# A change to a kernel

A Trainium2 kernel in raw Bass. Each change is traced through the code before it is run; then its result is given, and at the end why.

## The inputs

From the reference program:

~~~python
kernel_name = 'mk_early_fusion_embed_d1_tok_img768_r4_b86a06'
~~~

The reference program's inputs, by name, type and shape:

~~~text
x: float32 [8, 3, 112, 112]
x_txt: int32 [8, 512]
L0_tok_W_proj: float32 [192, 768]
L0_tok_b_proj: float32 [192]
L0_tok_gamma: float32 [192]
L0_tok_beta: float32 [192]
L0_txt_emb: float32 [8000, 192]
L0_txt_Wq: float32 [4, 192, 192]
L0_txt_bq: float32 [4, 192]
L0_txt_Wk: float32 [4, 192, 192]
L0_txt_bk: float32 [4, 192]
L0_txt_Wv: float32 [4, 192, 192]
L0_txt_bv: float32 [4, 192]
L0_txt_Wo: float32 [4, 192, 192]
L0_txt_bo: float32 [4, 192]
L0_txt_g1: float32 [4, 192]
L0_txt_bn1: float32 [4, 192]
L0_txt_W1: float32 [4, 192, 768]
L0_txt_bw1: float32 [4, 768]
L0_txt_W2: float32 [4, 768, 192]
L0_txt_bw2: float32 [4, 192]
L0_txt_g2: float32 [4, 192]
L0_txt_bn2: float32 [4, 192]
L0_attn_W_qkv: float32 [2304, 192]
L0_attn_scale: float32 [12]
L0_attn_W_out: float32 [192, 768]
L0_attn_b_out: float32 [192]
L0_ffn_gate_w: float32 [192, 8]
L0_ffn_w_up: float32 [8, 192, 768]
L0_ffn_b_up: float32 [8, 768]
L0_ffn_w_down: float32 [8, 768, 192]
L0_ffn_b_down: float32 [8, 192]
~~~

## The kernel

This version passes the check below. Parts that the changes do not touch are left out, as marked.

~~~python
import numpy as np
import concourse.bass as bass
from concourse import mybir
from contextlib import ExitStack
F32 = mybir.dt.float32
F32R = mybir.dt.float32r
BF16 = mybir.dt.bfloat16
I32 = mybir.dt.int32
U32 = mybir.dt.uint32
ALU = mybir.AluOpType
ACT = mybir.ActivationFunctionType
AX = mybir.AxisListType.X
B, IMG, TXT, D = 8, 49, 512, 192
N = IMG + TXT
P = 128
KC = 96
EPS = 1e-5
LAYERS, H1, DK = 4, 12, 16
FF = 768
H2, DH = 12, 64
EXPERTS = 8
VOCAB = 8000
BIG = 987654321.0
BASE = 16
# ... lines 25 to 29 left out
def embed_phase(nc, dram, tokens):
    TILES = B * TXT // P
# ... lines 32 to 34 left out
        sb = lambda n, s, d=F32: ctx.enter_context(nc.sbuf_tensor(n, s, d))
        sem = lambda n: ctx.enter_context(nc.semaphore(n))
        ids = sb("ids", [P, TILES], I32)
# ... lines 38 to 44 left out
        rows = sb("tok_rows", [P, 3, D])
# ... lines 46 to 54 left out
        ids_in, loaded, gathered, mm, dve, pool, stored = (
            sem(n) for n in ("ids_in", "tok_loaded", "gathered", "tok_mm", "tok_dve", "tok_pool", "tok_stored"))
        tick = sem("tok_tick")
        block = ctx.enter_context(nc.Block())
# ... lines 59 to 75 left out
        def _(g):
            g.wait_ge(dve, 4)
            for i in range(TILES):
                g.indirect_dma_start(words[:, i, :], None, dram["emb"],
                                     bass.IndirectOffsetOnAxis(ap=idu[:, i:i + 1], axis=0)).then_inc(gathered, 16)
            g.wait_ge(dve, 4 + 3 * IT)
            nc.gpsimd.memset(half[:, :], -0.5).then_inc(pool, 1)
            g.wait_ge(pool, 1)
            rsqrt_steps(nc, g, tick, rstd[0:98, :], mv[0:98, :, 1], var_eps[0:98, :], half[0:98, :], pool, 2)
            g.wait_ge(gathered, 16 * TILES)
            g.wait_ge(loaded, 64)
            for i in range(4):
                v = words[:, :, :].rearrange("p (b i) d -> p i b d", i=4)[:, i, :, :]
                nc.gpsimd.tensor_tensor(v, v, pos[:, i:i + 1, :].to_broadcast([P, B, D]), ALU.add).then_inc(pool, 1)
        @block.tensor
        def _(pe):
            pe.wait_ge(loaded, 64)
            for i in range(IT):
                for k in range(KT):
                    last = nc.tensor.matmul(ps[i][0:98, 0:D], patches[:, k, 98 * i:98 * i + 98], wproj[:, k, :],
                                            start=(k == 0), stop=(k == KT - 1))
                last.then_inc(mm, 1)
# ... lines 98 to 123 left out
RING = 3
def spread(main, side):
    out, done = [], 0
    for i, step in enumerate(main):
        out.append(step)
        due = len(side) * (i + 1) // len(main)
        out, done = out + side[done:due], due
    return out
class Counts:
    def __init__(self, steps, jobs, on_act, on_dve, start=None, first_job=0):
        self.steps, self.on_dve, self.first_job = steps, on_dve, first_job
        number = lambda kinds: {s: n for n, s in enumerate(x for x in steps if x[0] in kinds)}
        self.jobs = number(jobs)
# ... lines 137 to 142 left out
    def value(self, turn, name, step, turns_back=0):
        fixed = self.start[name] + self.tables[name][step] + 1 - turns_back * self.total(name)
        return turn * self.total(name) + fixed if self.looped else fixed
    looped = False
    def buffer(self, step):
        return (self.jobs[step] + self.first_job) % RING
    def freed(self, turn, step):
        j, order = self.jobs[step], list(self.jobs)
        if j < RING and not self.looped:
            return None
        before = order[j - RING]
        name = "dve" if before[0] in self.on_dve else "act"
        return name, self.value(turn, name, before, turns_back=1 if j < RING else 0)
class Region:
    def __init__(self, stage, past, steps, base, turn0, free, looped=False):
        self.stage, self.names, added = stage, stage.names, stage.added
        self.steps, self.turn0, self.looped, self.base, self.skip = steps, turn0, looped, base, len(past)
        every = self.every = past + steps
        self.where, self.sums = {}, {n: [0] for n in self.names}
        for i, step in enumerate(every):
# ... lines 163 to 165 left out
        free, used, opened, self.buffer, self.before = list(free), {}, {}, {}, {}
        self.free_at_start = None
        for i, step in enumerate(every):
# ... lines 169 to 185 left out
    def reached(self, it, name, i):
        fixed = self.base[name] + self.sums[name][i + 1] - self.sums[name][self.skip]
        return it * self.total(name) + fixed if self.looped else fixed
    def done(self, it, name, step, now):
        before = [i for i in self.where.get(step, []) if i < now + self.skip]
        return self.reached(it, name, before[-1]) if before else None
    def freed(self, it, now):
        i = self.before.get(now)
        if i is None:
            return None
        name = "dve" if self.every[i][0] in self.stage.on_dve else "act"
        return name, self.reached(it, name, i)
# ... lines 198 to 200 left out
ON_DVE = ("qk", "v", "max", "nt", "wo", "ft", "f2")
PARTS = {"v": 2, "wo": 2, "f1": 2, "f2": 4}
GROUP = 2
def half_steps(s, without=""):
# ... lines 205 to 215 left out
        step = next(left[k])
# ... lines 217 to 228 left out
    return step[0] not in PARTS or step[-1] == PARTS[step[0]] - 1
def first_part(step):
    return step[0] not in PARTS or step[-1] == 0
# ... lines 232 to 236 left out
def added(name, step):
    kind = step[0]
    if name == "pool":
        if kind == "split":
            return 4 if step[1] == "both" else 2
        return {"tx": 3, "wo": 2, "f2": 2, "res": 1, "ln": 3 if kind == "ln" and step[2] == 1 else 2}.get(kind, 0) * last_part(step)
    if name == "ln":
        return {"nt": 1, "wo": 8, "f2": 8, "ln": 4}.get(kind, 0) * last_part(step)
    return int(kind in {"mm": JOBS + ("pv",), "act": ON_ACT, "dve": ON_DVE}[name] and last_part(step))
class Encoder:
    names, on_dve = ("mm", "act", "dve", "ln", "pool"), ON_DVE
    added = staticmethod(added)
    @staticmethod
    def job(step):
        return None if step[0] not in JOBS else step[:-1] if step[0] in PARTS else step
    closes = staticmethod(last_part)
def encoder_phase(nc, dram, tokens):
# ... lines 254 to 264 left out
    with ExitStack() as ctx:
        sb = lambda n, s, d=F32: ctx.enter_context(nc.sbuf_tensor(n, s, d))
        sem = lambda n: ctx.enter_context(nc.semaphore(n))
        two = lambda n, s, d=F32: [sb(f"{n}{i}", s, d) for i in range(2)]
        ident = sb("ident", [P, P])
        raw = {"wqk": sb("wqk", [P, 2, 2 * D]), "w1": sb("w1", [P, 2, FF])}
        wqk, w1 = ([sb(f"{n}_{part}", raw[n].shape, F32R) for part in ("hi", "lo")] for n in ("wqk", "w1"))
# ... lines 272 to 277 left out
        rows = sb("enc_rows", [P, 6, D])
        h_in = two("h_in", [P, 4, D])
# ... lines 280 to 307 left out
        ring = [ctx.enter_context(nc.psum_tensor(f"ring{i}", [P, 2, 512], F32)) for i in range(RING)]
        acc = [ctx.enter_context(nc.psum_tensor(f"acc{i}", [P, 512], F32)) for i in range(2)]
        qk_dram = [nc.dram_tensor(f"qk_scratch{s}", [2, 2 * D, TXT], F32, kind="Internal").ap() for s in range(2)]
        fixed_in, mm, act, dve, ln, pool = (sem(n) for n in ("fixed_in", "mm", "act", "dve", "ln", "pool"))
# ... lines 312 to 314 left out
        h_loaded, res_in, spilled, max_in, stored = ([sem(f"{n}{s}") for s in range(2)] for n in
                                                     ("h_loaded", "res_in", "spilled", "max_in", "stored"))
        stacked = [[sem(f"stacked{s}_{g}") for g in range(3)] for s in range(2)]
        ones_set, tick = sem("ones_set"), sem("tick")
        h_dram = tokens[0:B * N, :].rearrange("(b n) d -> b n d", n=N)[:, IMG:N, :].rearrange(
            "b (i p) d -> b p i d", p=P)
        sems = {"mm": mm, "act": act, "dve": dve, "ln": ln, "pool": pool}
# ... lines 322 to 328 left out
        block = ctx.enter_context(nc.Block())
# ... lines 330 to 522 left out
                def link(ins):
                    at[0] += 1
                    ins.then_inc(ln, 1)
                    v.wait_ge(ln, ln_value())
# ... lines 527 to 719 left out
            def store(R, it, s, batch, now):
                await_step(sp, R, it, "pool", ("ln", s, 2), now)
                sp.sem_inc(tick, 1)
                sp.dma_start(h_dram[batch], h_out[:, :, :]).then_inc(stored[s], 16)
# ... lines 724 to 821 left out
TILES = [(i, min(P, N - P * i)) for i in range((N + P - 1) // P)]
# ... lines 823 to 829 left out
def batch_steps(without=""):
# ... lines 831 to 844 left out
    steps = [(k, next(left[k])) for k in A_ORDER]
    ahead = lambda x: x[0] in ("t", "ln") or x in (("lse", 0), ("maxt", 0)) or (
        x[0] in ("max", "sum") and x[1] < GH) or (x[0] == "qk" and x[2] < GH)
# ... lines 848 to 854 left out
class Attention:
    names, on_dve = ("mm", "act", "dve", "pool"), ("qk", "v", "maxt", "wo")
    on_pe = ("t", "qk", "v", "max", "maxt", "exp", "wo")
    @staticmethod
    def job(step):
        return ("max",) + step[1:] if step[0] == "sum" else step if step[0] in Attention.on_pe else None
    @staticmethod
    def closes(step):
        return step[0] != "max"
    @staticmethod
    def added(name, step):
        kind = step[0]
        if name == "pool":
            return int(kind == "exp" and step[1] % 2 == 1)
        if name == "act" and kind == "qk":
            return 2
        return int(kind in {"mm": Attention.on_pe + ("pv",), "act": ("t", "sum", "lse", "maxt", "exp"),
                            "dve": ("qk", "v", "max", "lse", "maxt", "take", "wo")}[name])
def flat(buf):
    return buf[:, :, :].rearrange("p a b -> p (a b)")[:, 512 - 2 * P:1024]
# ... lines 875 to 881 stand in the diff
    R_SECOND = Region(Attention, A_AHEAD + A_FIRST, A_BODY, R_FIRST.end(), 1, range(RING))
    R_LOOP = Region(Attention, A_BODY, A_BODY, R_SECOND.end(), 2, R_SECOND.free_at_start, looped=True)
# ... lines 884 to 888 left out
    with ExitStack() as ctx:
        sb = lambda n, s, d=F32: ctx.enter_context(nc.sbuf_tensor(n, s, d))
        sem = lambda n: ctx.enter_context(nc.semaphore("a_" + n))
        ident = sb("a_ident", [P, P])
# ... lines 893 to 901 left out
        xT = xT_and_shift[0:KC, :, :]
# ... lines 903 to 919 left out
        ring = [ctx.enter_context(nc.psum_tensor(f"a_ring{i}", [P, 2, 512], F32)) for i in range(RING)]
        acc = ctx.enter_context(nc.psum_tensor("a_acc", [P, 2, 512], F32))
        fixed_in, ready, loaded, loaded_again, mm, act, dve, ln, pool, stored = (sem(n) for n in (
# ... lines 923 to 929 stand in the diff
        def await_step(engine, R, it, name, step, now):
            value = R.done(it, name, step, now)
            if value is not None:
                engine.wait_ge(sems[name], value)
        def next_batch(R, h):
            return 1 if h < GH else 0
        block = ctx.enter_context(nc.Block())
        @block.sync
        def _(sp):
# ... lines 939 to 983 left out
            for dst, src in ((ident[:, :], dram["ident"]), (wqk[:, :, :], dram["a_wqk"]), (wv[:, :, :], dram["a_wv"]),
                             (wo[:, :, :], dram["a_wo"]), (b_out[:, :, :], dram["a_bout"].partition_broadcast(P)),
                             (scales[:, :], dram["a_scale"].partition_broadcast(P))):
                sp.dma_start(dst, src).then_inc(fixed_in, 16)
# ... lines 988 to 991 left out
            with sp.Fori(0, LOOPS) as it:
                steps(R_LOOP, it)
# ... lines 994 to 999 stand in the diff
                sp.wait_ge(placed[p], 48 * B)
        @block.gpsimd
# ... lines 1002 to 1126 left out
        def _(sc):
            def steps(R, it):
                for now, step in enumerate(R.steps):
# ... lines 1130 to 1157 left out
                    elif kind == "maxt":
                        g = step[1]
                        if g or R is not R_AHEAD:
                            sc.wait_ge(max_in[(g - 1) % GROUPS], per_batch(R, it, 32, 32))
                        nc.scalar.activation(shift_hi, flat(buf)[0:GH, 0:N], ACT.Copy).then_inc(act, 1)
                    elif kind == "exp":
                        h, i = step[1:]
                        r = TILES[i][1]
                        if h % 2 == 0:
# ... lines 1167 to 1172 stand in the diff
                steps(R, 0)
            with sc.Fori(0, LOOPS) as it:
# ... lines 1175 to 1261 left out
            for R in (R_FINAL, R_CLOSE):
                steps(R, 0)
# ... lines 1264 to 1273 stand in the diff
    assert turns * GT == T_ALL
    with ExitStack() as ctx:
        sb = lambda n, s, d=F32: ctx.enter_context(nc.sbuf_tensor(n, s, d))
# ... lines 1277 to 1283 stand in the diff
        logits = sb("r_logits", [P, GT, EXPERTS])
        stats = sb("r_stats", [P, GT, 6])
        mv = sb("r_mv", [P, GT, 2])
        rstd = sb("r_rstd", [P, GT])
        var_eps = sb("r_var_eps", [P, GT])
# ... lines 1289 to 1305 stand in the diff
                sp.dma_start(h[:, :, :], rows(fused, it)).then_inc(loaded, 16)
                sp.wait_ge(ln, it * (3 * GT) + (BASE + 3 * GT))
                sp.dma_start(rows(normed, it), xn[:, :, :]).then_inc(kept, 16)
# ... lines 1309 to 1315 stand in the diff
            with g.Fori(0, turns) as it:
                g.wait_ge(ln, it * (3 * GT) + (BASE + 2 * GT))
                rsqrt_steps(nc, g, tick, rstd[:, :], mv[:, :, 1], var_eps[:, :], half[:, :], rst, it * 2 + 1)
        @block.tensor
        def _(pe):
            pe.wait_ge(fixed_in, 32)
            with pe.Fori(0, turns) as it:
# ... lines 1323 to 1328 left out
                pe.wait_ge(xt_done, it + (BASE + 1))
                pe.wait_ge(lg_done, it + BASE)
                for i in range(GT):
                    for c in range(2):
                        last = nc.tensor.matmul(ps_g[:, EXPERTS * i:EXPERTS * i + EXPERTS], xT[:, c, P * i:P * i + P],
                                                gate_w[:, c, :], start=(c == 0), stop=(c == 1))
# ... lines 1335 to 1349 stand in the diff
                v.wait_ge(loaded, it * 16 + 16)
                for i in range(GT):
                    nc.vector.bn_stats(stats[:, i, :], h[:, i, :]).then_inc(ln, 1)
                v.wait_ge(ln, it * (3 * GT) + (BASE + GT))
# ... lines 1354 to 1356 left out
                v.wait_ge(rst, it * 2 + 2)
                v.wait_ge(kept, it * 32 + BASE)
                for i in range(GT):
                    nc.vector.tensor_scalar(xn[:, i, :], h[:, i, :], mv[:, i, 0:1], rstd[:, i:i + 1],
# ... lines 1361 to 1367 stand in the diff
        sem = lambda n: ctx.enter_context(nc.semaphore("p_" + n))
        logits = sb("p_logits", [P, T, E])
# ... lines 1370 to 1373 left out
        over = sb("p_over", [P, T, E, E])
# ... lines 1375 to 1378 left out
        before = sb("p_before", [P, P])
        ones = sb("p_ones", [P, P])
        run = [sb(f"p_run{k}", [P, T, E]) for k in range(2)]
        place = sb("p_place", [P, T, E])
        prod = [sb(f"p_prod{k}", [P, T, E]) for k in range(2)]
        slot_f = sb("p_slot_f", [P, 2, T])
        levels = sb("p_levels", [P, MOST])
        numbers = sb("p_numbers", [P, NBLOCKS])
        lane = sb("p_lane", [P, 1])
# ... lines 1388 to 1390 left out
        cum = sb("p_cum", [P, E, E])
        ends = sb("p_ends", [P, E])
# ... lines 1393 to 1404 stand in the diff
        def _(v):
            at = [0]
            def link(ins, name=None):
                at[0] += 1
                ins.then_inc(done, 1)
                v.wait_ge(done, at[0])
                if name:
                    progress[name] = at[0]
            tt = nc.vector.tensor_tensor
# ... lines 1414 to 1420 stand in the diff
            v.wait_ge(exp_done, 1)
            link(nc.vector.tensor_reduce(total[:, :], ex[:, :, :], AX, ALU.add))
            link(nc.vector.reciprocal(total[:, :], total[:, :]))
            link(tt(pr[:, :, :], ex[:, :, :], per_tile(total), ALU.mult))
            for e in range(E):
                mine = lambda n: pr[:, :, e:e + 1].to_broadcast([P, T, n])
                if e:
                    ins = tt(over[:, :, e, 0:e], pr[:, :, 0:e], mine(e), ALU.is_ge)
                if e < E - 1:
                    ins = tt(over[:, :, e, e + 1:E], pr[:, :, e + 1:E], mine(E - 1 - e), ALU.is_gt)
            link(ins)
            link(nc.vector.tensor_reduce(rank[:, :, :], over[:, :, :, :], AX, ALU.add))
            for k in range(2):
                ins = nc.vector.tensor_scalar(is_k[k][:, :, :], rank[:, :, :], float(k), None, ALU.is_equal)
            link(ins)
            for k in range(2):
                ins = tt(is_k[k][:, :, :], is_k[k][:, :, :], per_tile(valid), ALU.mult)
            link(ins)
            link(tt(sel[:, :, :], is_k[0][:, :, :], is_k[1][:, :, :], ALU.add), "selected")
            for k in range(2):
# ... lines 1441 to 1447 stand in the diff
            a, d = 0, 1
            while d < T:
# ... lines 1450 to 1463 left out
            for k in range(2):
                ins = tt(prod[k][:, :, :], is_k[k][:, :, :], place[:, :, :], ALU.mult)
            link(ins)
            for k in range(2):
                ins = nc.vector.tensor_reduce(slot_f[:, k, :], prod[k][:, :, :], AX, ALU.add)
            link(ins)
            link(nc.vector.tensor_copy(slot[:, :, :], slot_f[:, :, :]), "slots")
# ... lines 1471 to 1481 stand in the diff
            for dst, src in ((valid[:, :], dram["valid"]), (before[:, :], dram["before"]), (lane[:, :], dram["lane"]),
                             (levels[:, :], dram["levels"].partition_broadcast(P)),
# ... lines 1484 to 1493 stand in the diff
            nc.scalar.activation(ex[:, :, :], logits[:, :, :], ACT.Exp).then_inc(exp_done, 1)
        @block.tensor
        def _(pe):
            pe.wait_ge(fixed_in, 96)
            pe.wait_ge(done, progress["selected"])
            rhs = sel[:, :, :].rearrange("p t e -> p (t e)")
            nc.tensor.matmul(ps[0][:, 0:T * E], before[:, :], rhs, start=True, stop=True)
# ... lines 1501 to 1711 stand in the diff
    a = {k: np.asarray(v) for k, v in inputs.items()}
# ... lines 1713 to 1727 left out
    chunks = lambda w: w.reshape(w.shape[:-2] + (2, KC, w.shape[-1])).swapaxes(-3, -2)
# ... lines 1729 to 1758 left out
    arrays, dram = {}, {}
    for name, value in laid.items():
        arrays[f"in_{name}"] = con(value)
        dram[name] = nc.dram_tensor(f"in_{name}", value.shape, mybir.dt.from_np(value.dtype), kind="ExternalInput").ap()
# ... lines 1763 to 1766 left out
~~~

## The check

Each version is built for the chip and then run in the instruction-level simulator with its race detector on. The run must end, and the outputs must be finite and agree with the reference within bounds. A version can fail by a data race, a semaphore race, a deadlock, NaN or inf, wrong values, a read of memory that it has not written, or a refusal by the build. The simulator fills memory that was never written with NaN and refuses most reads of bytes that still belong to an earlier tile.

## Change 1, to the kernel above

~~~diff
--- before.py
+++ after.py
@@ -875,7 +875,7 @@
 def rows_of(t, b):
     v = t[0:t.shape[0] // N * N, :].rearrange("(b n) d -> b n d", n=N)
     return (v[:, 0:4 * P, :].rearrange("b (i p) d -> b p i d", p=P)[b], v[:, 4 * P:N, :][b])
-def attention_phase(nc, dram, tokens, fused):
+def attention_phase(nc, dram, tokens, fused, table):
     start = {n: BASE for n in Attention.names}
     R_AHEAD = Region(Attention, [], A_AHEAD, start, -1, range(RING))
     R_FIRST = Region(Attention, A_AHEAD, A_FIRST, R_AHEAD.end(), 0, range(RING))
@@ -923,7 +923,7 @@
             "fixed_in", "ready", "loaded", "loaded_again", "mm", "act", "dve", "ln", "pool", "stored"))
         placed = [sem(f"placed{p}") for p in range(PAIRS)]
         max_in = [sem(f"max_in{g}") for g in range(GROUPS)]
-        rst, pool_res, tick = sem("rst"), sem("pool_res"), sem("tick")
+        rst, pool_res, tick, made = sem("rst"), sem("pool_res"), sem("tick"), sem("made")
         sems = {"mm": mm, "act": act, "dve": dve, "pool": pool}
         def per_batch(R, it, each, more):
             return it * each + (R.turn0 * each + more)
@@ -994,6 +994,7 @@
             for R in (R_FINAL, R_CLOSE):
                 steps(R, 0)
             sp.wait_ge(stored, 32 * B + BASE)
+            sp.wait_ge(made, 16 * 7)
             for g in range(GROUPS):
                 sp.wait_ge(max_in[g], 32 * B)
             for p in range(PAIRS):
@@ -1167,6 +1168,14 @@
                             await_step(sc, R, it, "mm", ("pv", (h // 2 - 1) % PAIRS, i), now)
                         nc.scalar.activation(probs[i][0:r, h % 2, :], flat(buf)[0:r, 0:N], ACT.Exp).then_inc(act, 1)
             sc.sem_inc(act, BASE)
+            rows = table[:, :].rearrange("(e p) c -> p e c", p=P)
+            up = dram["wup_rows"].rearrange("(e k) (c f) -> c k e f", e=EXPERTS, c=2)
+            for dst, src in ((rows[0:KC, :, 0:FF], up[0]), (rows[KC:P, :, 0:FF], up[1, 0:P - KC]),
+                             (rows[0:D - P, :, FF:2 * FF], up[1, P - KC:KC]), (rows[D - P:P, :, FF:2 * FF], up[1, P - KC:KC]),
+                             (rows[:, :, WDOWN:BDOWN], dram["wdown_rows"].rearrange("(e p) c -> p e c", p=P)),
+                             (rows[:, :, BDOWN:BUP], dram["bdown"].partition_broadcast(P)),
+                             (rows[:, :, BUP:ROW], dram["bup_rows"].rearrange("(e p) c -> p e c", p=P))):
+                sc.dma_start(dst, src).then_inc(made, 16)
             sc.wait_ge(fixed_in, 96)
             sc.wait_ge(ready, 5)
             for R in (R_AHEAD, R_FIRST, R_SECOND):
@@ -1264,10 +1273,12 @@
 T_ALL = (B * N + P - 1) // P
 R_LAST = B * N - P * (T_ALL - 1)
 GT = 12
-BLOCK = 2 * P
+BLOCK = 4 * P
 NBLOCKS = (2 * B * N + EXPERTS * (BLOCK - 1)) // BLOCK
-PLACES = 4
-NBLOCKS += -NBLOCKS % PLACES
+XW = 208
+TABLES, XS = 4, 2
+WDOWN, BDOWN, BUP = 2 * FF, 2 * FF + 6 * D, 2 * FF + 7 * D
+ROW = BUP + 6
 MOST = (B * N + BLOCK - 1) // BLOCK
 def route_phase(nc, dram, fused, normed, logits_dram, slots_in):
     turns = T_ALL // GT
@@ -1277,7 +1288,8 @@
         sem = lambda n: ctx.enter_context(nc.semaphore("r_" + n))
         ident = sb("r_ident", [P, P])
         gate_w = sb("r_gate_w", [KC, 2, EXPERTS])
-        zeros = sb("r_zeros", [P, 1, D])
+        zeros = sb("r_zeros", [P, 4, XW])
+        lane = sb("r_lane", [P, 1])
         h = sb("r_h", [P, GT, D])
         xn = sb("r_xn", [P, GT, D])
         xT = sb("r_xT", [KC, 2, GT * P])
@@ -1289,17 +1301,18 @@
         half = sb("r_half", [P, GT])
         ps_t = ctx.enter_context(nc.psum_tensor("r_ps_t", [P, 2, GT * P], F32))
         ps_g = ctx.enter_context(nc.psum_tensor("r_ps_g", [P, 512], F32))
-        fixed_in, zeroed, padded, filled, loaded, ln, rst, mm_t, mm_g, xt_done, lg_done, kept, tick = (
-            sem(n) for n in ("fixed_in", "zeroed", "padded", "filled", "loaded", "ln", "rst", "mm_t", "mm_g", "xt", "lg",
+        fixed_in, lane_in, zeroed, padded, filled, loaded, ln, rst, mm_t, mm_g, xt_done, lg_done, kept, tick = (
+            sem(n) for n in ("fixed_in", "lane_in", "zeroed", "padded", "filled", "loaded", "ln", "rst", "mm_t", "mm_g", "xt", "lg",
                              "kept", "tick"))
-        rows = lambda t, k: t[:, :].rearrange("(g i p) d -> g p i d", p=P, i=GT)[k]
+        rows = lambda t, k: t[0:P * T_ALL, :].rearrange("(g i p) d -> g p i d", p=P, i=GT)[k]
         block = ctx.enter_context(nc.Block())
         @block.sync
         def _(sp):
             sp.dma_start(ident[:, :], dram["ident"]).then_inc(fixed_in, 16)
             sp.dma_start(gate_w[:, :, :], dram["gate_w"]).then_inc(fixed_in, 16)
+            sp.dma_start(lane[:, :], dram["lane"]).then_inc(lane_in, 16)
             sp.wait_ge(zeroed, 1)
-            sp.dma_start(fused[B * N:P * T_ALL, :], zeros[0:P - R_LAST, 0, :]).then_inc(padded, 16)
+            sp.dma_start(fused[B * N:B * N + BLOCK, :].rearrange("(p i) d -> p i d", i=4), zeros[:, :, 0:D]).then_inc(padded, 16)
             sp.wait_ge(padded, 16)
             with sp.Fori(0, turns) as it:
                 sp.wait_ge(ln, it * (3 * GT) + BASE)
@@ -1309,7 +1322,7 @@
                 sp.wait_ge(lg_done, it + (BASE + 1))
                 sp.dma_start(rows(logits_dram, it), logits[:, :, :]).then_inc(kept, 16)
             sp.wait_ge(kept, 32 * turns + BASE)
-            sp.wait_ge(filled, 16)
+            sp.wait_ge(filled, 16 * NBLOCKS)
         @block.gpsimd
         def _(g):
             nc.gpsimd.memset(half[:, :], -0.5)
@@ -1335,15 +1348,20 @@
                 last.then_inc(mm_g, 1)
         @block.scalar
         def _(sc):
-            sc.wait_ge(zeroed, 1)
-            sc.dma_start(slots_in[:, :].rearrange("(p n) d -> p n d", p=P),
-                         zeros[:, :, :].to_broadcast([P, NBLOCKS * BLOCK // P, D])).then_inc(filled, 16)
+            sc.wait_ge(zeroed, 2)
+            for n in range(NBLOCKS):
+                sc.dma_start(slots_in[n * BLOCK:(n + 1) * BLOCK, :].rearrange("(p i) d -> p i d", i=4), zeros[:, :, :]).then_inc(filled, 16)
             with sc.Fori(0, turns) as it:
                 sc.wait_ge(mm_t, it + 1)
                 nc.scalar.activation(xT[:, :, :], ps_t[0:KC, :, :], ACT.Copy).then_inc(xt_done, 1)
         @block.vector
         def _(v):
             nc.vector.memset(zeros[:, :, :], 0.0).then_inc(zeroed, 1)
+            v.wait_ge(zeroed, 1)
+            v.wait_ge(lane_in, 16)
+            for i in range(4):
+                ins = nc.vector.tensor_scalar(zeros[:, i, D:D + 1], lane[:, :], 4.0, float(B * N + i), ALU.mult, ALU.add)
+            ins.then_inc(zeroed, 1)
             for s in (ln, xt_done, lg_done, kept):
                 v.sem_inc(s, BASE)
             with v.Fori(0, turns) as it:
@@ -1361,7 +1379,7 @@
                                             ALU.subtract, ALU.mult).then_inc(ln, 1)
                 v.wait_ge(mm_g, it + 1)
                 nc.vector.tensor_copy(logits[:, :, :].rearrange("p i e -> p (i e)"), ps_g[:, 0:GT * EXPERTS]).then_inc(lg_done, 1)
-def place_phase(nc, dram, logits_dram, normed, slots_in, expert_rows, weight, slot):
+def place_phase(nc, dram, logits_dram, normed, slots_in, which):
     E, T = EXPERTS, T_ALL
     with ExitStack() as ctx:
         sb = lambda n, s, d=F32: ctx.enter_context(nc.sbuf_tensor(n, s, d))
@@ -1393,12 +1411,12 @@
         base = sb("p_base", [P, E])
         past = sb("p_past", [P, NBLOCKS, E])
         owner = sb("p_owner", [P, NBLOCKS])
-        rows_f = sb("p_rows_f", [P, 3, NBLOCKS])
-        rows_i = sb("p_rows_i", [P, NBLOCKS, 3], U32)
-        xn = sb("p_xn", [P, T, D])
+        slot = sb("p_slot", [P, 2, T], U32)
+        token = sb("p_token", [P, T])
+        xn = [sb(f"p_xn{k}", [P, T, XW]) for k in range(2)]
         ps = [ctx.enter_context(nc.psum_tensor(f"p_ps{k}", [P, 512], F32)) for k in range(2)]
-        fixed_in, lg_in, xn_in, done, exp_done, mm, kept, scattered = (
-            sem(n) for n in ("fixed_in", "lg_in", "xn_in", "done", "exp", "mm", "kept", "scattered"))
+        fixed_in, lg_in, xn_in, done, exp_done, mm, scattered = (
+            sem(n) for n in ("fixed_in", "lg_in", "xn_in", "done", "exp", "mm", "scattered"))
         block = ctx.enter_context(nc.Block())
         progress = {}
         @block.vector
@@ -1414,7 +1432,12 @@
             per_tile = lambda t: t[:, :].rearrange("p (i a) -> p i a", a=1).to_broadcast([P, T, E])
             nc.vector.memset(ones[:, :], 1.0)
             nc.vector.memset(over[:, :, :, :], 0.0)
+            for k in range(2):
+                ins = nc.vector.memset(xn[k][:, :, D + 2:XW], 0.0)
+            link(ins)
             v.wait_ge(fixed_in, 96)
+            link(nc.vector.tensor_scalar(token[:, 0:NBLOCKS], numbers[:, :], float(P), lane[:, 0:1], ALU.mult, ALU.add))
+            link(nc.vector.tensor_scalar(token[:, NBLOCKS:T], token[:, 0:T - NBLOCKS], float(P * NBLOCKS), None, ALU.add))
             v.wait_ge(lg_in, 16)
             link(nc.vector.tensor_reduce(top[:, :], logits[:, :, :], AX, ALU.max))
             link(tt(logits[:, :, :], logits[:, :, :], per_tile(top), ALU.subtract), "shifted")
@@ -1441,7 +1464,8 @@
                 ins = tt(prod[k][:, :, :], is_k[k][:, :, :], pr[:, :, :], ALU.mult)
             link(ins)
             for k in range(2):
-                ins = nc.vector.tensor_reduce(weight[:, k, :], prod[k][:, :, :], AX, ALU.add)
+                nc.vector.tensor_copy(xn[k][:, :, D], token[:, :])
+                ins = nc.vector.tensor_reduce(xn[k][:, :, D + 1], prod[k][:, :, :], AX, ALU.add)
             link(ins)
             v.wait_ge(mm, 1)
             link(nc.vector.tensor_copy(run[0][:, :, :].rearrange("p t e -> p (t e)"), ps[1][:, 0:T * E]))
@@ -1471,11 +1495,8 @@
             link(tt(past[:, :, :], ends[:, :].rearrange("p (a e) -> p a e", a=1).to_broadcast([P, NBLOCKS, E]),
                     numbers[:, :].rearrange("p (n a) -> p n a", a=1).to_broadcast([P, NBLOCKS, E]), ALU.is_le))
             link(nc.vector.tensor_reduce(owner[:, :], past[:, :, :], AX, ALU.add))
-            link(nc.vector.tensor_scalar(rows_f[:, 2, :], owner[:, :], float(E - 1), None, ALU.min))
-            for k, per in enumerate((KC, P)):
-                ins = nc.vector.tensor_scalar(rows_f[:, k, :], rows_f[:, 2, :], float(per), lane[:, 0:1], ALU.mult, ALU.add)
-            link(ins)
-            link(nc.vector.tensor_copy(rows_i[:, :, :].rearrange("p n k -> p k n"), rows_f[:, :, :]), "rows")
+            link(nc.vector.tensor_scalar(owner[:, :], owner[:, :], float(E - 1), float(P), ALU.min, ALU.mult))
+            link(nc.vector.tensor_scalar(which[:, :], owner[:, :], lane[:, 0:1], None, ALU.add))
         @block.sync
         def _(sp):
             sp.dma_start(logits[:, :, :], logits_dram[:, :].rearrange("(t p) e -> p t e", p=P)).then_inc(lg_in, 16)
@@ -1484,10 +1505,8 @@
                              (numbers[:, :], dram["numbers"].partition_broadcast(P)),
                              (upto[:, :, :], dram["upto"].partition_broadcast(P))):
                 sp.dma_start(dst, src).then_inc(fixed_in, 16)
-            sp.dma_start(xn[:, :, :], normed[:, :].rearrange("(t p) d -> p t d", p=P)).then_inc(xn_in, 16)
-            sp.wait_ge(done, progress["rows"])
-            sp.dma_start(expert_rows[:, :].rearrange("(n p) k -> p n k", p=P), rows_i[:, :, :]).then_inc(kept, 16)
-            sp.wait_ge(kept, 16)
+            for k in range(2):
+                sp.dma_start(xn[k][:, :, 0:D], normed[:, :].rearrange("(t p) d -> p t d", p=P)).then_inc(xn_in, 16)
         @block.scalar
         def _(sc):
             sc.wait_ge(done, progress["shifted"])
@@ -1501,211 +1520,186 @@
             nc.tensor.matmul(ps[1][:, 0:T * E], ones[:, :], rhs, start=True, stop=True).then_inc(mm, 1)
         @block.gpsimd
         def _(g):
-            g.wait_ge(xn_in, 16)
+            g.wait_ge(xn_in, 32)
             g.wait_ge(done, progress["slots"])
             for i in range(T):
                 r = P if i < T - 1 else R_LAST
                 for k in range(2):
                     g.indirect_dma_start(slots_in, bass.IndirectOffsetOnAxis(ap=slot[0:r, k, i:i + 1], axis=0),
-                                         xn[0:r, i, :], None).then_inc(scattered, 16)
+                                         xn[k][0:r, i, :], None).then_inc(scattered, 16)
             g.wait_ge(scattered, 32 * T)
-def block_steps():
-    out = [("t", 0)]
-    for b in range(PLACES):
-        out += [("up", b, m) for m in range(4)]
-        out += [("t", b + 1)] if b + 1 < PLACES else []
-        out += [("up", b, 4), ("up", b, 5)]
-        out += [("down", b, 0), ("down", b, 1)]
-    return out
-def blocks_phase(nc, dram, slots_in, slots_out, expert_rows):
-    C = Counts(block_steps(), ("t", "up", "down"), ("up",), ("t", "down"))
-    C.looped = True
-    assert len(C.jobs) % RING == 0 and NBLOCKS % PLACES == 0
-    turns = NBLOCKS // PLACES
+BUFFERS = 8
+def blocks_steps():
+    ahead = lambda n: [("hi", n, 0), ("hi", n, 1), ("lo", n, 0), ("lo", n, 1), ("t", n, 0), ("t", n, 1)]
+    out = ahead(0)
+    for n in range(NBLOCKS):
+        turn = [("up", n, 0), ("hi", n + 1, 0), ("up", n, 1), ("down", n - 1, 0), ("t", n + 1, 0), ("up", n, 2), ("hi", n + 1, 1),
+                ("lo", n + 1, 0), ("t", n + 1, 1), ("up", n, 3), ("down", n - 1, 1), ("lo", n + 1, 1), ("up", n, 4), ("up", n, 5)]
+        out += [x for x in turn if 0 <= x[1] < NBLOCKS]
+    return out + [("down", NBLOCKS - 1, 0), ("down", NBLOCKS - 1, 1)]
+class Blocks:
+    names, on_dve = ("mm", "act", "dve"), ("t", "down")
+    @staticmethod
+    def job(step):
+        return step if step[0] in ("t", "up", "down") else None
+    @staticmethod
+    def closes(step):
+        return True
+    @staticmethod
+    def added(name, step):
+        return {"mm": {"t": 1, "up": 1, "down": 1}, "act": {"up": 1, "hi": 1}, "dve": {"t": 2, "down": 2, "lo": 1}}[name].get(step[0], 0)
+def blocks_phase(nc, dram, table_dram, slots_in, fused, which, out_dram):
+    R = Region(Blocks, [], blocks_steps(), {n: 0 for n in Blocks.names}, 0, range(BUFFERS))
+    LAST = len(R.steps)
+    reached = lambda name, step: R.done(0, name, step, LAST)
     with ExitStack() as ctx:
         sb = lambda n, s, d=F32: ctx.enter_context(nc.sbuf_tensor(n, s, d))
-        each = lambda n, s, d=F32: [sb(f"m_{n}{b}", s, d) for b in range(PLACES)]
+        each = lambda k, n, s, d=F32: [sb(f"m_{n}{b}", s, d) for b in range(k)]
         sem = lambda n: ctx.enter_context(nc.semaphore("m_" + n))
+        LOW = D - P
         ident = sb("m_ident", [P, P])
-        which = each("which", [P, 3], U32)
-        wup = each("wup", [KC, 2, FF])
-        wdown = each("wdown", [P, 6, D])
-        bup = each("bup", [P, 6])
-        bdown = each("bdown", [P, D])
-        x = each("x", [P, 2, D])
-        xT = each("xT", [KC, 2, BLOCK])
-        hid = each("hid", [P, 6, BLOCK])
-        y = each("y", [P, 2, D])
-        ring = [ctx.enter_context(nc.psum_tensor(f"m_ring{i}", [P, 2, 512], F32)) for i in range(RING)]
-        fixed_in, mm, act, dve, tick = (sem(n) for n in ("fixed_in", "mm", "act", "dve", "tick"))
-        which_in, gathered, x_in, stored = ([sem(f"{n}{b}") for b in range(PLACES)] for n in ("which_in", "gathered", "x_in", "stored"))
-        sems = {"mm": mm, "act": act, "dve": dve}
+        table = each(TABLES, "table", [P, ROW])
+        w_hi = each(2, "wup_hi", [P, 2, FF], F32R)
+        w_lo = each(2, "wup_lo", [P, 2, FF], F32R)
+        x = each(XS, "x", [P, 4, XW])
+        ids = sb("m_ids", [P, NBLOCKS, 4], U32)
+        part = sb("m_part", [P, NBLOCKS, 4])
+        x_hi = each(2, "x_hi", [P, 2, BLOCK], F32R)
+        x_lo = each(2, "x_lo", [P, BLOCK], F32R)
+        hid = each(2, "hid", [P, 6, BLOCK])
+        y = each(2, "y", [P, 4, D])
+        ring = [ctx.enter_context(nc.psum_tensor(f"m_ring{i}", [P, 512], F32)) for i in range(BUFFERS)]
+        fixed_in, mm, act, dve, stored = (sem(n) for n in ("fixed_in", "mm", "act", "dve", "stored"))
+        scattered = [sem(f"scattered{k}") for k in range(2)]
+        gathered, x_in = [sem(f"gathered{b}") for b in range(TABLES)], [sem(f"x_in{b}") for b in range(XS)]
+        sems = {"act": act, "dve": dve}
         block = ctx.enter_context(nc.Block())
-        of_block = lambda t, n: t[:, :].rearrange("(n i p) d -> n p i d", p=P, i=2)[n]
         @block.sync
         def _(sp):
             sp.dma_start(ident[:, :], dram["ident"]).then_inc(fixed_in, 16)
-            with sp.Fori(0, turns) as it:
-                for b in range(PLACES):
-                    sp.wait_ge(dve, C.value(it, "dve", ("down", b, 1), turns_back=1))
-                    sp.sem_inc(tick, 1)
-                    sp.dma_start(which[b][:, :], expert_rows[:, :].rearrange("(n p) k -> n p k", p=P)[it * PLACES + b]).then_inc(which_in[b], 16)
-                    sp.dma_start(x[b][:, :, :], of_block(slots_in, it * PLACES + b)).then_inc(x_in[b], 16)
+            for n in range(NBLOCKS):
+                if n >= XS:
+                    sp.wait_ge(dve, reached("dve", ("t", n - XS, 1)))
+                rows = slots_in[n * BLOCK:(n + 1) * BLOCK, :].rearrange("(p i) d -> p i d", i=4)
+                sp.dma_start(x[n % XS][:, :, :], rows).then_inc(x_in[n % XS], 16)
+            for s in (0, 1):
+                sp.wait_ge(scattered[s], 64 * ((NBLOCKS + 1 - s) // 2))
+            flat = lambda t: t.rearrange("r d -> (r d)").rearrange("(p f) -> p f", p=P)
+            sp.dma_start(flat(out_dram[0:B * N, :]), flat(fused[0:B * N, :])).then_inc(stored, 16)
+            sp.wait_ge(stored, 16)
         @block.gpsimd
         def _(g):
-            with g.Fori(0, turns) as it:
-                for b in range(PLACES):
-                    g.wait_ge(which_in[b], it * 16 + 16)
-                    g.wait_ge(dve, C.value(it, "dve", ("down", b, 1), turns_back=1))
-                    g.sem_inc(tick, 1)
-                    for dst, table, k, r in ((wup[b][:, :, :].rearrange("p c f -> p (c f)"), "wup_rows", 0, KC),
-                                             (wdown[b][:, :, :].rearrange("p k d -> p (k d)"), "wdown_rows", 1, P),
-                                             (bup[b][:, :], "bup_rows", 1, P), (bdown[b][:, :], "bdown", 2, P)):
-                        g.indirect_dma_start(dst, None, dram[table],
-                                             bass.IndirectOffsetOnAxis(ap=which[b][0:r, k:k + 1], axis=0)).then_inc(gathered[b], 16)
+            def gather(n):
+                g.indirect_dma_start(table[n % TABLES][:, :], None, table_dram,
+                                     bass.IndirectOffsetOnAxis(ap=which[:, n:n + 1], axis=0)).then_inc(gathered[n % TABLES], 16)
+            for n in range(TABLES):
+                gather(n)
+            for n in range(NBLOCKS):
+                for j in range(2):
+                    g.wait_ge(dve, reached("dve", ("down", n, j)))
+                    if n and j == 0:
+                        g.wait_ge(scattered[(n - 1) % 2], 64 * ((n + 1) // 2))
+                    for i in (2 * j, 2 * j + 1):
+                        g.indirect_dma_start(fused, bass.IndirectOffsetOnAxis(ap=ids[:, n, i:i + 1], axis=0),
+                                             y[n % 2][:, i, :], None, compute_op=ALU.add).then_inc(scattered[n % 2], 16)
+                if n + TABLES < NBLOCKS:
+                    gather(n + TABLES)
+            for s in (0, 1):
+                g.wait_ge(scattered[s], 64 * ((NBLOCKS + 1 - s) // 2))
         @block.tensor
         def _(pe):
             pe.wait_ge(fixed_in, 16)
-            with pe.Fori(0, turns) as it:
-                for step in C.steps:
-                    kind, b = step[0], step[1]
-                    buf = ring[C.buffer(step)]
-                    name, value = C.freed(it, step)
-                    pe.wait_ge(sems[name], value)
-                    if kind == "t":
-                        pe.wait_ge(x_in[b], it * 16 + 16)
-                        for c in range(2):
-                            for i in range(2):
-                                last = nc.tensor.transpose(buf[0:KC, 0, BLOCK * c + P * i:BLOCK * c + P * i + P],
-                                                           x[b][:, i, KC * c:KC * c + KC], ident[:, :])
-                    elif kind == "up":
-                        m = step[2]
-                        if m == 0:
-                            pe.wait_ge(gathered[b], it * 64 + 64)
-                            pe.wait_ge(dve, C.value(it, "dve", ("t", b)))
-                        for c in range(2):
-                            last = nc.tensor.matmul(buf[:, 0, 0:BLOCK], wup[b][:, c, P * m:P * m + P], xT[b][:, c, :],
-                                                    start=(c == 0), stop=(c == 1))
-                    else:
-                        i = step[2]
-                        if i == 0:
-                            pe.wait_ge(act, C.value(it, "act", ("up", b, 5)))
+            for now, step in enumerate(R.steps):
+                kind, n, m = step
+                if kind not in ("t", "up", "down"):
+                    continue
+                buf = ring[R.buffer[now]]
+                freed = R.freed(0, now)
+                if freed:
+                    pe.wait_ge(sems[freed[0]], freed[1])
+                if kind == "t":
+                    pe.wait_ge(x_in[n % XS], 16 * (n // XS) + 16)
+                    k, cols = ((P, slice(0, P)), (LOW, slice(P, D)))[m]
+                    for i in range(4):
+                        last = nc.tensor.transpose(buf[0:k, P * i:P * i + P], x[n % XS][:, i, cols], ident[:, :])
+                elif kind == "up":
+                    if m == 0:
+                        pe.wait_ge(act, reached("act", ("hi", n, 1)))
+                        pe.wait_ge(dve, max(reached("dve", ("lo", n, 1)), reached("dve", ("t", n, 1))))
+                    f, hi, lo, xh, xl = slice(P * m, P * m + P), w_hi[n % 2], w_lo[n % 2], x_hi[n % 2], x_lo[n % 2]
+                    for i, (w, v) in enumerate(((hi[:, 0, f], xh[:, 0, :]), (hi[:, 0, f], xl[:, :]), (lo[:, 0, f], xh[:, 0, :]),
+                                                (hi[:, 1, f], xh[:, 1, :]), (lo[0:LOW, 1, f], xh[0:LOW, 1, :]))):
+                        last = nc.tensor.matmul(buf[:, 0:BLOCK], w, v, start=(i == 0), stop=(i == 4))
+                else:
+                    if m == 0:
+                        pe.wait_ge(act, reached("act", ("up", n, 5)))
+                    for i in (2 * m, 2 * m + 1):
                         for k in range(6):
-                            last = nc.tensor.matmul(buf[:, 0, 0:D], hid[b][:, k, P * i:P * i + P], wdown[b][:, k, :],
+                            last = nc.tensor.matmul(buf[:, D * (i % 2):D * (i % 2) + D], hid[n % 2][:, k, P * i:P * i + P],
+                                                    table[n % TABLES][:, WDOWN + D * k:WDOWN + D * k + D],
                                                     start=(k == 0), stop=(k == 5))
-                    last.then_inc(mm, 1)
+                last.then_inc(mm, 1)
         @block.scalar
         def _(sc):
-            def store(it, b):
-                sc.wait_ge(dve, C.value(it, "dve", ("down", b, 1)))
-                sc.sem_inc(tick, 1)
-                sc.dma_start(of_block(slots_out, it * PLACES + b), y[b][:, :, :]).then_inc(stored[b], 16)
-            sc.sem_inc(act, BASE)
-            with sc.Fori(0, turns) as it:
-                for step in C.steps:
-                    kind, b = step[0], step[1]
-                    if kind != "up":
-                        continue
-                    buf = ring[C.buffer(step)]
-                    sc.wait_ge(mm, C.value(it, "mm", step))
-                    m = step[2]
+            for now, step in enumerate(R.steps):
+                kind, n, m = step
+                if kind == "hi":
                     if m == 0:
-                        sc.wait_ge(gathered[b], it * 64 + 64)
-                    nc.scalar.activation(hid[b][:, m, :], buf[:, 0, 0:BLOCK], ACT.Gelu, bias=bup[b][:, m:m + 1]).then_inc(act, 1)
-                    if m == 5 and b:
-                        store(it, b - 1)
-                store(it, PLACES - 1)
-            for b in range(PLACES):
-                sc.wait_ge(stored[b], turns * 16 + BASE)
+                        sc.wait_ge(gathered[n % TABLES], 16 * (n // TABLES) + 16)
+                    nc.scalar.activation(w_hi[n % 2][:, m, :], table[n % TABLES][:, FF * m:FF * m + FF], ACT.Copy).then_inc(act, 1)
+                elif kind == "up":
+                    sc.wait_ge(mm, reached("mm", step))
+                    nc.scalar.activation(hid[n % 2][:, m, :], ring[R.buffer[now]][:, 0:BLOCK], ACT.Gelu,
+                                         bias=table[n % TABLES][:, BUP + m:BUP + m + 1]).then_inc(act, 1)
         @block.vector
         def _(v):
-            for s in (mm, dve, *stored):
-                v.sem_inc(s, BASE)
-            with v.Fori(0, turns) as it:
-                for step in C.steps:
-                    if step[0] == "up":
-                        continue
-                    b, buf = step[1], ring[C.buffer(step)]
-                    if step[0] == "t":
-                        v.wait_ge(mm, C.value(it, "mm", step))
-                        nc.vector.tensor_copy(xT[b][:, :, :].rearrange("p c n -> p (c n)"), buf[0:KC, 0, :]).then_inc(dve, 1)
-                        continue
-                    i = step[2]
-                    if i == 0:
-                        v.wait_ge(stored[b], it * 16 + BASE)
-                        v.wait_ge(gathered[b], it * 64 + 64)
-                    v.wait_ge(mm, C.value(it, "mm", step))
-                    nc.vector.tensor_tensor(y[b][:, i, :], buf[:, 0, 0:D], bdown[b][:, :], ALU.add).then_inc(dve, 1)
-def combine_phase(nc, fused, slots_out, weight, slot, out_dram):
-    T, CH = T_ALL, 6
-    chunks = T // CH
-    with ExitStack() as ctx:
-        sb = lambda n, s, d=F32: ctx.enter_context(nc.sbuf_tensor(n, s, d))
-        sem = lambda n: ctx.enter_context(nc.semaphore("c_" + n))
-        h = sb("c_h", [P, T, D])
-        got = [sb(f"c_got{k}", [P, T, D]) for k in range(2)]
-        h_in, set_up, done, stored = (sem(n) for n in ("h_in", "set_up", "done", "stored"))
-        gathered = [sem(f"gathered{c}") for c in range(chunks)]
-        rows = lambda t, c: t[0:P * (T - 1), :].rearrange("(t p) d -> p t d", p=P)[:, CH * c:min(CH * c + CH, T - 1), :]
-        block = ctx.enter_context(nc.Block())
-        @block.gpsimd
-        def _(g):
-            g.wait_ge(set_up, 1)
-            for i in range(T):
-                r = P if i < T - 1 else R_LAST
-                for k in range(2):
-                    g.indirect_dma_start(got[k][0:r, i, :], None, slots_out,
-                                         bass.IndirectOffsetOnAxis(ap=slot[0:r, k, i:i + 1], axis=0)).then_inc(gathered[i // CH], 16)
-        @block.vector
-        def _(v):
-            for k in range(2):
-                ins = nc.vector.memset(got[k][:, T - 1, :], 0.0)
-            ins.then_inc(set_up, 1)
-            v.wait_ge(h_in, 16)
-            at = 0
-            for c in range(chunks):
-                v.wait_ge(gathered[c], 32 * CH)
-                t = slice(CH * c, CH * c + CH)
-                for k in range(2):
-                    w = weight[:, k, t].rearrange("p (i a) -> p i a", a=1).to_broadcast([P, CH, D])
-                    ins = nc.vector.tensor_tensor(got[k][:, t, :], got[k][:, t, :], w, ALU.mult)
-                ins.then_inc(done, 1)
-                for k in range(2):
-                    at += 1
-                    v.wait_ge(done, at)
-                    nc.vector.tensor_tensor(h[:, t, :], h[:, t, :], got[k][:, t, :], ALU.add).then_inc(done, 1)
-                at += 1
-                v.wait_ge(done, at)
-        @block.sync
-        def _(sp):
-            sp.dma_start(h[:, :, :], fused[:, :].rearrange("(t p) d -> p t d", p=P)).then_inc(h_in, 16)
-            for c in range(chunks):
-                sp.wait_ge(done, 3 * c + 3)
-                last = min(CH * c + CH, T - 1)
-                sp.dma_start(rows(out_dram, c), h[:, CH * c:last, :]).then_inc(stored, 16)
-            sp.dma_start(out_dram[P * (T - 1):B * N, :], h[0:R_LAST, T - 1, :]).then_inc(stored, 16)
-            sp.wait_ge(stored, 16 * (chunks + 1))
-def experts_phase(nc, dram, fused, out_dram):
+            for now, step in enumerate(R.steps):
+                kind, n, m = step
+                if kind == "lo":
+                    v.wait_ge(act, reached("act", ("hi", n, m)))
+                    r = (P, LOW)[m]
+                    nc.vector.tensor_tensor(w_lo[n % 2][0:r, m, :], table[n % TABLES][0:r, FF * m:FF * m + FF],
+                                            w_hi[n % 2][0:r, m, :].bitcast(F32), ALU.subtract).then_inc(dve, 1)
+                elif kind == "t":
+                    buf, xh = ring[R.buffer[now]], x_hi[n % 2]
+                    v.wait_ge(mm, reached("mm", step))
+                    r = (P, LOW)[m]
+                    if m == 0:
+                        nc.vector.tensor_copy(ids[:, n, :], x[n % XS][:, :, D])
+                        nc.vector.tensor_copy(part[:, n, :], x[n % XS][:, :, D + 1])
+                    nc.vector.tensor_copy(xh[0:r, m, :], buf[0:r, 0:BLOCK]).then_inc(dve, 1)
+                    v.wait_ge(dve, reached("dve", step) - 1)
+                    low = x_lo[n % 2][:, :] if m == 0 else xh[LOW:P, 1, :]
+                    nc.vector.tensor_tensor(low, buf[0:r, 0:BLOCK], xh[0:r, m, :].bitcast(F32), ALU.subtract).then_inc(dve, 1)
+                elif kind == "down":
+                    if m == 0 and n >= 2:
+                        v.wait_ge(scattered[n % 2], 64 * (n // 2))
+                    v.wait_ge(mm, reached("mm", step))
+                    out = y[n % 2][:, 2 * m:2 * m + 2, :]
+                    bias = table[n % TABLES][:, BDOWN:BDOWN + D].rearrange("p (i d) -> p i d", i=1).to_broadcast([P, 2, D])
+                    nc.vector.tensor_tensor(out, ring[R.buffer[now]][:, 0:2 * D].rearrange("p (i d) -> p i d", i=2), bias,
+                                            ALU.add).then_inc(dve, 1)
+                    v.wait_ge(dve, reached("dve", step) - 1)
+                    share = part[:, n, 2 * m:2 * m + 2].rearrange("p (i a) -> p i a", a=1).to_broadcast([P, 2, D])
+                    nc.vector.tensor_tensor(out, out, share, ALU.mult).then_inc(dve, 1)
+def experts_phase(nc, dram, fused, table, out_dram):
     internal = lambda n, s, d=F32: nc.dram_tensor(n, s, d, kind="Internal").ap()
     normed = internal("normed", [P * T_ALL, D])
     logits = internal("gate_logits", [P * T_ALL, EXPERTS])
-    slots_in = internal("slots_in", [NBLOCKS * BLOCK, D])
-    slots_out = internal("slots_out", [NBLOCKS * BLOCK, D])
-    expert_rows = internal("expert_rows", [NBLOCKS * P, 3], U32)
+    slots_in = internal("slots_in", [NBLOCKS * BLOCK, XW])
     with ExitStack() as ctx:
-        weight = ctx.enter_context(nc.sbuf_tensor("weight", [P, 2, T_ALL], F32))
-        slot = ctx.enter_context(nc.sbuf_tensor("slot", [P, 2, T_ALL], U32))
+        which = ctx.enter_context(nc.sbuf_tensor("which", [P, NBLOCKS], U32))
         route_phase(nc, dram, fused, normed, logits, slots_in)
-        place_phase(nc, dram, logits, normed, slots_in, expert_rows, weight, slot)
-        blocks_phase(nc, dram, slots_in, slots_out, expert_rows)
-        combine_phase(nc, fused, slots_out, weight, slot, out_dram)
+        place_phase(nc, dram, logits, normed, slots_in, which)
+        blocks_phase(nc, dram, table, slots_in, fused, which, out_dram)
 def build(nc, dram, out):
     tokens = nc.dram_tensor("tokens", [(B + 1) * N, D], F32, kind="Internal").ap()
-    fused = nc.dram_tensor("fused", [P * T_ALL, D], F32, kind="Internal").ap()
+    fused = nc.dram_tensor("fused", [B * N + BLOCK, D], F32, kind="Internal").ap()
+    table = nc.dram_tensor("expert_table", [EXPERTS * P, ROW], F32, kind="Internal").ap()
     embed_phase(nc, dram, tokens)
     encoder_phase(nc, dram, tokens)
-    attention_phase(nc, dram, tokens, fused)
-    experts_phase(nc, dram, fused, out.rearrange("b n d -> (b n) d"))
+    attention_phase(nc, dram, tokens, fused, table)
+    experts_phase(nc, dram, fused, table, out.rearrange("b n d -> (b n) d"))
 def kernel(**inputs):
     import concourse.bacc as _bacc
     from concourse.bass_utils import run_bass_kernel_spmd as _run
~~~

### Trace

1. Hunks in order.
 - Attention: new argument `table`, new semaphore `made`, seven DMAs on the scalar queue into `table`, and `sp.wait_ge(made, 16 * 7)`.
 - Constants: BLOCK 256 to 512, PLACES gone, new XW=208, TABLES=4, XS=2 and ROW offsets.
 - Route: `zeros` becomes [P,4,208] with ids in column 192, `lane`/`lane_in` are new, the pad is 512 rows, and there is one fill DMA per block.
 - Place: `slot`, `token` and two wide `xn`; the weight moves into column 193; `which` replaces `expert_rows`.
 - Blocks: rewritten as a straight list of steps with 8 PSUM banks, F32R hi/lo up projection and scatter-add into `fused`.
 - Combine phase removed. `fused` is [B*N+512, D].

2. Numbers. B*N = 4488, T_ALL = 36, R_LAST = 8. NBLOCKS = (8976+4088)//512 = 25, so there are 12800 slots. Padding over 8 experts costs at most 8·511, so 25 blocks hold every case. MOST = 9. BDOWN = 1536+1152 = 2688, BUP = 2880, ROW = 2886. `rows_of` on 5000 rows gives 5000//561 = 8 batches, unchanged.

3. Table build. `up` is [2, 96, 8, 768]. Columns 0:768 take feature p: p<96 from `up[0]`, p 96..127 from `up[1, 0:32]`. Columns 768:1536 take 128+p from `up[1, 32:96]` at partitions 0..63, and the same again at 64..127. Shapes are 96/32/64/64 partitions and agree. Down 1152, bias 192 and up-bias 6 columns complete the row of 2886. Seven DMAs give 112, which `made` awaits in full before the attention block ends. The gathers come in a later block. Local `rows` in the scalar function could shadow a name used in its `steps`; those lines are partly left out.

4. Route, `zeros`. Is there a race between the pad DMA at `zeroed` 1 and the ids written by Vector? The DMA reads `zeros[:, :, 0:D]`, columns 0..191; the `tensor_scalar` writes column 192. The bytes are disjoint. The fill DMAs read all 208 columns but wait for `zeroed` 2, attached to the last of four writes, and `lane` is awaited by `lane_in` 16. `filled` ends at 16·25 = 400, awaited. The pad covers rows 4488..4999 and is awaited before rows up to 4607 are loaded.

5. Route, BASE increments. They now come after the wait on `lane`. Can another increment of `xt_done`, `lg_done` or `kept` overtake them? The first ACT increment needs `mm_t`, which needs normalised rows, hence Vector's loop, which follows the increments. `sp` stands at `ln` ≥ 16. The order is kept.

6. Place. `token[:, 0:25]` = 128t+p, then `token[:, 25:36]` adds 3200 to 11 columns, after a `link`. `xn` columns: 0:192 by DMA (`xn_in` 32), 192 token, 193 weight, 194:208 memset; every byte of the scattered row is written. The gpsimd queue waits for `xn_in` 32 and for "slots", which is later on Vector than the linked column writes. `progress` values are recomputed, so the extra links shift no constant. The two `xn` take 2·36·208·4 = 59904 bytes per partition, which is modest. `which` = min(owner,7)·128+lane, linked at the end. How `levels` scales with BLOCK is left out.

7. Block memory. The tables take 46176 bytes, w_hi and w_lo 24576, x 6656, x_hi and x_lo 12288, hid 24576, y 6144, and the rest is small: about 122 KB. PSUM is 8·2 KiB, exactly the eight banks, one per ring buffer.

8. Counts per block: mm 10, act 8, dve 10. `t` and `down` each add 2 on DVE, and the code issues two incremented instructions in each; `lo` issues one. `reached(...) - 1` therefore names the first half of the step, and both dependent second instructions wait for it.

9. Step order, turn n on PE: up0, up1, down(n-1,0), t(n+1,0), up2, t(n+1,1), up3, down(n-1,1), up4, up5. DVE: down(n-1,0), t(n+1,0), lo(n+1,0), t(n+1,1), down(n-1,1), lo(n+1,1). ACT: up0, hi(n+1,0), up1, up2, hi(n+1,1), then up3 to up5. Does any wait point forward? PE at down(n-1,0) needs act up(n-1,5), from the previous turn; up(n,0) needs hi(n,1), lo(n,1) and t(n,1), also previous. For n=0 all come from `ahead(0)`. Turn 24 drops n+1, and two final downs follow. No cycle. Ring reuse goes through `R.freed`, whose body for choosing buffers is partly left out.

10. Overwrites.
 - w_hi[n%2] at hi(n,0): ACT has just passed mm of up(n-1,0), which follows up(n-2,5) on PE; MATMULs complete in program order, as the Trainium skill's TensorE page says. lo(n-2) precedes because PE waited for it.
 - x_hi and x_lo at t(n,0): DVE waits for a transpose later than up(n-2,5).
 - hid[n%2] at up(n,0): down(n-2,1) is in the previous turn.
 - x[n%2]: `sp` waits for dve t(n-2,1); the id and weight copies come before that increment, behind mm, whose transpose had awaited `x_in`.
 - table[n%4]: gather(n+4) follows dve down(n,1), behind all readers.

11. Operands. `lo[0:64,1]` with `xh[0:64,1]` start at partition 0. `xh[64:128,1]` receives buf[0:64] minus xh[0:64]: one PSUM input, one SBUF input, output at partition 64. w_lo[64:128,1] is never written and never read. The five products give hi·xh, hi·xl and lo·xh for both chunks, the duplicate weights supplying hi·xl for the second.

12. Slot geometry. Transpose i puts slot 4j+i in column 128i+j; down reads that slice, so y[p,i] is slot 4p+i, matching ids[p,n,i]. The two down groups in one bank are closed one after the other, so the second `start` harms no open sum.

13. Scatter-add. The DMA page warns that repeated indices in one accumulating DMA lose sums, and that concurrent accumulates to the same bytes do too. Within a block a token occurs once per expert, and pad ids 4488+4p+i are distinct. Between blocks: n=1 waits scattered[0]≥64; n=2 waits scattered[1]≥64; n=3 waits scattered[0]≥128; n=24 waits scattered[1]≥64·12 = 768. All four DMAs of the preceding block have landed each time. y reuse: n=2 waits scattered[0]≥64, n=24 scattered[0]≥768, blocks 0..22. Pads carry share 0 times a finite value.

14. Output. Totals are 64·13 and 64·12, awaited before the copy; 4488·192/128 = 6732 divides. `fused` then holds the residual plus both weighted experts.

15. Weighing: no fault follows from the printed lines. The riskiest access is the accumulating scatter into `fused`; `g.wait_ge(scattered[(n - 1) % 2], 64 * ((n + 1) // 2))` closes it between blocks, and distinct ids close it within one. Residual doubt lies in how four unordered accumulates are judged and in the left-out host constants. The forecast is that the version passes.

Verdict before the run: it passes the check (chance of passing: 77 in 100).

### Result

The version passed the check. It also gave the right result on a Trainium2 chip.

## Why change 1 passed

A near version failed with a data race:

~~~text
RaceCondition: Single-core race (core 0)
READ(fused) without proper synchronization with prior op WRITE(fused) that updates m_scattered to 80, but this READ only waited on m_scattered >= 64. Both are SDMA packets (numbered per (queue, engine) ring, over the whole run, in the order their producers registered them): prior is packet #113 on SWDGE queue 0 (qPoolDynamic) engine 8; current is packet #114 on SWDGE queue 0 (qPoolDynamic) engine 8: same ring (engine 8), but no packet from #113 up to (not including) #114 carries DMB, and a bit on the later packet itself orders nothing before it. Remedy: DMB on the earlier packet (or one betwee [cut]
[cut]
~~~

From that version to this one (the hunks that bear on the fault; 9 others are left out):

~~~diff
--- before.py
+++ after.py
@@ -1313,5 +1313,5 @@
             sp.dma_start(lane[:, :], dram["lane"]).then_inc(lane_in, 16)
             sp.wait_ge(zeroed, 1)
-            sp.dma_start(fused[B * N:B * N + P, :], zeros[:, 0, 0:D]).then_inc(padded, 16)
+            sp.dma_start(fused[B * N:B * N + BLOCK, :].rearrange("(p i) d -> p i d", i=4), zeros[:, :, 0:D]).then_inc(padded, 16)
             sp.wait_ge(padded, 16)
             with sp.Fori(0, turns) as it:
@@ -1360,5 +1360,7 @@
             v.wait_ge(zeroed, 1)
             v.wait_ge(lane_in, 16)
-            nc.vector.tensor_scalar(zeros[:, :, D], lane[:, :].to_broadcast([P, 4]), float(B * N), None, ALU.add).then_inc(zeroed, 1)
+            for i in range(4):
+                ins = nc.vector.tensor_scalar(zeros[:, i, D:D + 1], lane[:, :], 4.0, float(B * N + i), ALU.mult, ALU.add)
+            ins.then_inc(zeroed, 1)
             for s in (ln, xt_done, lg_done, kept):
                 v.sem_inc(s, BASE)
@@ -1690,9 +1692,8 @@
         route_phase(nc, dram, fused, normed, logits, slots_in)
         place_phase(nc, dram, logits, normed, slots_in, which)
-        blocks_phase(nc, dram, table, slots_in, fused, which)
-        finish_phase(nc, fused, out_dram)
+        blocks_phase(nc, dram, table, slots_in, fused, which, out_dram)
 def build(nc, dram, out):
     tokens = nc.dram_tensor("tokens", [(B + 1) * N, D], F32, kind="Internal").ap()
-    fused = nc.dram_tensor("fused", [B * N + P, D], F32, kind="Internal").ap()
+    fused = nc.dram_tensor("fused", [B * N + BLOCK, D], F32, kind="Internal").ap()
     table = nc.dram_tensor("expert_table", [EXPERTS * P, ROW], F32, kind="Internal").ap()
     embed_phase(nc, dram, tokens)
~~~

The place most easily broken is the accumulating scatter. A block issues four indirect DMAs with `compute_op=ALU.add` into `fused`. Waits stand between blocks and before `j == 1` for `dve`, but none on `scattered` separates the four. They are safe only if no row is named twice in the block. Real tokens occur once per expert, so only padding slots can collide.

The deciding line is `float(B * N + i)` with `lane` times 4.0. Padding slot (p, i) gets row 4488 + 4p + i, 512 distinct rows up to 4999, and `fused` has B*N + BLOCK = 5000 rows.

The near version wrote `lane` + B*N, broadcast over all four columns, with only 128 padding rows. Slots (p, 0) to (p, 3) then named one row. Its message fits. It names one semaphore `m_scattered`, where the passing version has two, and the near version's waits are not printed. If that one semaphore counts all blocks, 64 is the state after block 0 and the WRITE raising it to 80 is block 1's first scatter. The adjacent packets #113 and #114 on one ring then make the READ likely the second scatter of block 1, on a shared padding row; the message prints no row. That block 0 raised nothing fits a block full of real tokens (not run).

The rule comes from the message and the Trainium skill's DMA page: an accumulate reads and later writes, and sharing a ring does not order a later accumulate's read after an earlier one's write.

The trace in hindsight. The forecast was right. Step 13 decided it: "pad ids 4488+4p+i are distinct", together with the full count of the preceding block before each new one. Recounted: n=3 waits 64·(4//2) = 128 on `scattered[0]`, n=24 waits 64·(25//2) = 768 on `scattered[1]`, and the ends are 832 and 768. The SBUF sums, 10/8/10 increments per block and 25 blocks also recount correctly. Step 9 left ring reuse to `R.freed`, which is printed but rests on left-out lines of `Region`, and step 6 left `levels` open, whose values are not printed; the pass in the simulator and the right result on the chip settle them for this input, along with how four unordered accumulates to distinct rows are judged.

To carry over. When several accumulating scatter DMAs of one block run without a wait between them, check that the indices are distinct across all of them, padding entries included, and that the destination has a row for each padding index.
